# A change to a kernel

A Trainium2 kernel in Tile. Each change is traced through the code before it is run; then its result is given, and at the end why.

## The inputs

The reference program's inputs, by name, type and shape:

~~~text
L0_attn_x: float32 [4, 1024, 256]
L0_attn_w_qkv: float32 [768, 256]
L0_attn_w_proj: float32 [256, 256]
L0_attn_b_proj: float32 [256]
L0_attn_q_gamma: float32 [16]
L0_attn_q_beta: float32 [16]
L0_attn_k_gamma: float32 [16]
L0_attn_k_beta: float32 [16]
L0_ffn_w_gate: int32 [768, 256]
L0_ffn_w_up: int32 [768, 256]
L0_ffn_w_down: int32 [256, 768]
L1_attn_w_qkv: float32 [256, 768]
L1_attn_w_out: float32 [256, 256]
L1_attn_head_scales: float32 [8]
L1_ffn_norm_weight: float32 [256]
L1_ffn_router_weight: float32 [16, 256]
L1_ffn_router_bias: float32 [16]
L1_ffn_fc1_weight: float32 [12, 1024, 256]
L1_ffn_fc1_bias: float32 [12, 1024]
L1_ffn_fc2_weight: float32 [12, 256, 1024]
L1_ffn_fc2_bias: float32 [12, 256]
L1_ffn_constant_vectors: float32 [2, 256]
~~~

## The kernel

This version passes the check below. Parts that the changes do not touch are left out, as marked.

~~~python
from contextlib import ExitStack
import numpy as np
import concourse.bass as bass
import concourse.tile as tile
from concourse import mybir
from concourse._compat import with_exitstack
from concourse.masks import make_identity
F32 = mybir.dt.float32
BF16 = mybir.dt.bfloat16
I32 = mybir.dt.int32
AF = mybir.ActivationFunctionType
ALU = mybir.AluOpType
# ... lines 13 to 15 left out
P = 128
B, S, C = 4, 1024, 256
N = B * S
NT = N // P
TB = S // P
H0, D0, G0 = 16, 16, 4
H1, D1, G1 = 8, 32, 2
FF0 = 768
FF1, E, EM, CAP = 1024, 16, 12, 512
ECH = CAP // P
NSLOT = EM * CAP
ROW = C + 4
NEG = -1.0e30
@with_exitstack
def postln_layers_kernel(ctx: ExitStack, tc: tile.TileContext, a: dict, out: bass.AP):
    nc = tc.nc
    const = ctx.enter_context(tc.tile_pool(name="const", bufs=1))
    dram = ctx.enter_context(tc.tile_pool(name="dram", bufs=1, space=DRAM))
# ... lines 34 to 37 left out
    nc.gpsimd.affine_select(
        out=mask_w[:, 384:512],
        in_=mask_w[:, 384:512],
        pattern=[[-1, P]],
        compare_op=ALU.is_ge,
        fill=NEG,
        base=0,
        channel_multiplier=1,
# ... lines 46 to 48 left out
    nc.gpsimd.memset(neg_half, -0.5)
    ident_h = const.tile([P, P], BF16, name="ident_h")
    nc.vector.tensor_copy(ident_h, ident)
    ones_h = const.tile([P, P], BF16, name="ones_h")
# ... lines 53 to 59 stand in the diff
        out=before, in_=before, pattern=[[1, P]], compare_op=ALU.is_gt, fill=0.0, base=0, channel_multiplier=-1
    )
    ones = const.tile([P, P], F32, name="ones")
    nc.gpsimd.memset(ones, 1.0)
    eidx_i = const.tile([P, E], I32, name="eidx_i")
    nc.gpsimd.iota(eidx_i, pattern=[[1, E]], base=-E, channel_multiplier=0)
# ... lines 66 to 72 stand in the diff
    count = const.tile([P, E], F32, name="count")
    nc.gpsimd.memset(count, 0.0)
    spacer = const.tile([P, 1], F32, name="spacer")
    spacer2 = const.tile([P, 1], F32, name="spacer2")
    def transpose_to(dst, src, pool, name, copy):
# ... lines 78 to 81 left out
        copy(dst, pt[:, : n * P].rearrange("p (n q) -> p n q", n=n))
    def inv_std(work, var, n, name, rs=None):
        if rs is None:
            rs = work.tile([P, n], F32, tag="rstd", bufs=4, name=f"rs_{name}")
        nc.gpsimd.tensor_scalar(rs, var, 1e-5, None, ALU.add)
        nc.gpsimd.tensor_tensor(rs, rs, neg_half.to_broadcast([P, n]), ALU.pow)
        return rs
    def normalise(x, mean, rs):
        nc.vector.tensor_scalar(x, x, mean, rs, ALU.subtract, ALU.mult)
    with ExitStack() as main:
# ... lines 92 to 97 left out
        fa = only_first.enter_context(tc.tile_pool(name="fa", bufs=1, side="right"))
        ordered = ExitStack()
        ordered.enter_context(tc.manual_schedule())
        due = []
        now_at = [0]
        def later(n, fn):
            due.append((now_at[0] + n, fn))
# ... lines 105 to 110 left out
        def flush():
            while due:
                tick()
        def bank(name, big):
# ... lines 115 to 124 stand in the diff
        xin0 = [act.tile([P, 2, 256], F32, tag="pe", bufs=4, name=f"xin0_{j}") for j in range(4)]
        def load_xin0(j):
            nc.sync.dma_start(xin0[j], a["xT"][:, j * 256 : (j + 1) * 256].rearrange("(c p) n -> p c n", p=P))
        nc.sync.dma_start(w0[:, :, 0:256], w0_in[:, :, 0:256])
# ... lines 129 to 134 left out
        cosT = fa.tile([P, TB, D0], F32, tag="tmp", bufs=1, name="cosT")
        nc.scalar.dma_start(cosT, a["cos"].rearrange("(t p) d -> p t d", p=P))
        sinT = act.tile([P, TB, D0], F32, tag="q1", bufs=G1, name="sinT")
        nc.scalar.dma_start(sinT, a["sin"].rearrange("(t p) d -> p t d", p=P))
        gam = act.tile([P, 2, D0], F32, tag="avs", bufs=2, name="gam")
        nc.scalar.dma_start(gam.rearrange("p s d -> p (s d)"), a["gamma"].partition_broadcast(P))
        bet = act.tile([P, 2, D0], F32, tag="avs", bufs=2, name="bet")
        nc.scalar.dma_start(bet.rearrange("p s d -> p (s d)"), a["beta"].partition_broadcast(P))
        nc.scalar.activation(spacer, neg_half, AF.Sqrt, scale=-1.0)
        wsum0 = act.tile([P, 2, 16], F32, tag="hT", bufs=1, name="wsum0")
        def centre(pr):
            w4 = w0[:, :, pr * 256 : (pr + 1) * 256].rearrange("p c (h d) -> p c h d", h=16)
            nc.vector.tensor_reduce(wsum0, w4, AX.X, ALU.add)
# ... lines 148 to 153 stand in the diff
        for s in range(2):
            k = float(D0) ** -0.5 if s == 0 else 1.0
            c_, s_, b_ = [fa.tile([P, TB, D0], F32, name=f"rope_{n}_{s}") for n in ("gc", "gs", "bt")]
            x_ = fa.tile([P, TB, D0], F32, tag="tmpz", bufs=1, name=f"rope_x_{s}")
            for dst, vec, m in ((c_, gam, k * D0**0.5), (b_, bet, k)):
                nc.vector.tensor_tensor(dst, cosT, vec[:, s : s + 1, :].to_broadcast([P, TB, D0]), ALU.mult)
                nc.vector.tensor_scalar_mul(dst, dst, m)
            for dst, vec, m in ((s_, gam, k * D0**0.5), (x_, bet, k)):
                for to, of in swaps:
                    nc.vector.tensor_tensor(
                        dst[:, :, to], sinT[:, :, to], vec[:, s : s + 1, of].to_broadcast([P, TB, half]), ALU.mult
                    )
                nc.vector.tensor_scalar_mul(dst, dst, m)
            nc.vector.tensor_tensor(b_, b_, x_, ALU.add)
            gc.append(c_)
            gs.append(s_)
# ... lines 170 to 178 left out
        va0 = fa.tile([P, TB, H0, 32], F32, name="va0")
# ... lines 180 to 183 left out
        def project_qk(pr):
            b = 0
            xr = fa.tile([P, TB, 2, 8, D0], F32, tag="xr", bufs=1, name=f"xr_{b}_{pr}")
            ss = fa.tile([P, TB, 2, 8], F32, tag="ss", bufs=1, name=f"ss_{b}_{pr}")
            heads[b, pr] = (xr, ss)
            flat = ss.rearrange("p t s h -> p (t s h)")
            def roots(lo, hi):
                r = flat[:, lo:hi]
                nc.vector.tensor_scalar_add(r, r, D0 * 1e-6)
                nc.scalar.activation(r, r, AF.Sqrt)
                nc.vector.reciprocal(r, r)
            def piece(j, big):
                ps = bank(f"qk0_{b}_{pr}_{j}", big)
                for i in range(2):
                    for c in range(2):
                        nc.tensor.matmul(
                            ps[:, i * 256 : (i + 1) * 256],
                            xin0[j][:, c, i * P : (i + 1) * P],
                            w0[:, c, pr * 256 : (pr + 1) * 256],
                            start=c == 0,
                            stop=c == 1,
                        )
                sq = act.tile([P, 512], F32, tag="nmT", bufs=2, name=f"sq0_{b}_{pr}_{j}")
                nc.scalar.activation(sq, ps, AF.Square)
                nc.scalar.copy(xr[:, 2 * j : 2 * j + 2].rearrange("p t s h d -> p (t s h d)"), ps)
                def sums():
                    nc.vector.tensor_reduce(
                        flat[:, j * 32 : (j + 1) * 32], sq.rearrange("p (h d) -> p h d", d=D0), AX.X, ALU.add
                    )
                if pr:
                    later(1, sums)
                    if j == 3:
                        later(2, lambda: roots(0, 128))
                else:
                    sums()
                    if j % 2:
                        roots(j // 2 * 64, j // 2 * 64 + 64)
# ... lines 221 to 227 stand in the diff
                        nc.tensor.matmul(
                            ps[:, i * 256 : (i + 1) * 256],
                            xin[:, c, i * P : (i + 1) * P],
                            w0[:, c, 512:768],
# ... lines 232 to 237 stand in the diff
        for b in range(1, B):
            v_d[b] = dram.tile([P, TB * C], F32, name=f"v_d{b}")
            for pr in range(2):
                qk_d[b, pr] = dram.tile([P, TB * 256], F32, name=f"qk_d{b}{pr}")
                ss_d[b, pr] = dram.tile([P, TB * 16], F32, name=f"ss_d{b}{pr}")
        def half(ps, xin, i, cols):
            for c in range(2):
                nc.tensor.matmul(
                    ps[:, 0:256], xin[:, c, i * P : (i + 1) * P], w0[:, c, cols], start=c == 0, stop=c == 1
                )
        def stash_qk(b, pr):
            kept = {}
            def piece(j, i, big):
                if (j, i) == (0, 0):
# ... lines 252 to 258 stand in the diff
                nc.scalar.copy(x[:, i * 256 : (i + 1) * 256], ps[:, 0:256])
                if i == 0:
                    return
                def squares():
                    sq = act.tile([P, 512], F32, tag="q1", bufs=G1, name=f"sqs_{b}_{pr}_{j}")
                    nc.gpsimd.tensor_tensor(sq, x, x, ALU.mult)
                    ss = kept["ss"][:, j * 32 : (j + 1) * 32]
                    later(1, lambda: nc.vector.tensor_reduce(ss, sq.rearrange("p (h d) -> p h d", d=D0), AX.X, ALU.add))
                def store():
                    nc.sync.dma_start(qk_d[b, pr], kept["x"])
                    nc.sync.dma_start(ss_d[b, pr], kept["ss"])
                later(1, squares)
                if j == 3:
                    later(3, store)
            return [lambda big, j=j, i=i: piece(j, i, big) for j in range(4) for i in range(2)]
        def stash_v(b):
# ... lines 275 to 281 stand in the diff
                x = kept["x"]
                nc.scalar.copy(x[:, i * 256 : (i + 1) * 256], ps[:, 0:256])
                if i == 1:
                    later(1, lambda: nc.sync.dma_start(v_d[b][:, j * 512 : (j + 1) * 512], x))
            return [lambda big, j=j, i=i: piece(j, i, big) for j in range(4) for i in range(2)]
        def load_heads(b, pr):
            xr = fa.tile([P, TB, 2, 8, D0], F32, tag="xr", bufs=1, name=f"xr_{b}_{pr}")
            ss = fa.tile([P, TB, 2, 8], F32, tag="ss", bufs=1, name=f"ss_{b}_{pr}")
            heads[b, pr] = (xr, ss)
            flat = ss.rearrange("p t s h -> p (t s h)")
            nc.sync.dma_start(flat, ss_d[b, pr])
            nc.sync.dma_start(xr.rearrange("p t s h d -> p (t s h d)"), qk_d[b, pr])
            def roots(k):
                if k == 0:
                    nc.gpsimd.tensor_scalar(flat, flat, D0 * 1e-6, None, ALU.add)
                p = flat[:, 16 * k : 16 * k + 16]
                nc.gpsimd.tensor_tensor(p, p, neg_half.to_broadcast([P, 16]), ALU.pow)
            for k in range(8):
                later(1 + k, lambda k=k: roots(k))
        def load_v(b):
# ... lines 302 to 311 stand in the diff
                xr, ss = heads[b, g // 2]
                hs = slice(4 * (g % 2), 4 * (g % 2) + 4)
                def over_heads(v, ts):
                    return v[:, ts, :].unsqueeze(2).to_broadcast([P, 4, 4, v.shape[-1]])
                engines = engines or {(0, 0): nc.gpsimd, (1, 0): nc.gpsimd, (0, 1): nc.gpsimd, (1, 1): nc.gpsimd}
                def rotate(s, u):
                    eng, to_tok = engines[s, u], (self.tok, tokk)[s]
                    ts = slice(4 * u, 4 * u + 4)
                    x = xr[:, ts, s, hs, :]
                    if eng is nc.gpsimd:
                        y = fa.tile([P, 4, 4, D0], F32, tag="tmp", bufs=1, name=f"y0_{b}_{g}_{s}_{u}")
                    else:
                        y = act.tile([P, 4, 4, D0], F32, tag="q1", bufs=G1, name=f"y0_{b}_{g}_{s}_{u}")
                    pool, tag = (fa, "tmpz") if eng is nc.gpsimd else (act, "sg")
                    z = pool.tile([P, 4, 4, D0], F32, tag=tag, bufs=1, name=f"z0_{b}_{g}_{s}_{u}")
                    if (s, u) == (0, 0):
                        eng.memset(self.tok[:, :, :, 16:17], 0.0)
                    for to, of in swaps:
                        eng.tensor_tensor(z[:, :, :, to], x[:, :, :, of], over_heads(gs[s][:, :, to], ts), ALU.mult)
                        yield
                    eng.tensor_tensor(y, x, over_heads(gc[s], ts), ALU.mult)
                    yield
                    eng.tensor_tensor(y, y, z, ALU.add)
                    yield
                    eng.tensor_tensor(y, y, ss[:, ts, s, hs].unsqueeze(3).to_broadcast([P, 4, 4, D0]), ALU.mult)
                    yield
                    eng.tensor_tensor(to_tok[:, ts, :, 0:D0], y, over_heads(bt[s], ts), ALU.add)
                    yield
# ... lines 340 to 346 left out
            def rotate(self, n=None):
                while n is None or n > 0:
                    if next(self.left, self) is self:
                        return
                    n = n if n is None else n - 1
# ... lines 352 to 369 left out
            def close(self, u):
                ts = slice(4 * u, 4 * u + 4)
                nc.vector.tensor_tensor(
                    self.tok[:, ts, :, 16], self.part[:, ts, 0, :], self.part[:, ts, 1, :], ALU.min
                )
        class Attend:
# ... lines 376 to 391 left out
            def values(self, i):
# ... lines 393 to 430 left out
        def add_residual(b, t, ps, name):
            if t % 2 == 0:
                mvs[b] = act.tile([P, 2, 2], F32, tag="mv", bufs=4, name=f"mv_{name}_{b}_{t}")
            x, mv = xs[b, t], mvs[b]
            nc.vector.tensor_tensor(x, ps, x, ALU.add)
            st = act.tile([P, 6], F32, tag="bnst", bufs=4, name=f"st_{name}_{b}_{t}")
            nc.vector.bn_stats(st, x)
            nc.vector.bn_aggr(mv[:, t % 2], st)
            if t % 2:
                key = (b, t // 2)
                def root():
                    rs = inv_std(act, mv[:, :, 1], 2, f"{name}_{b}_{t}")
# ... lines 443 to 449 left out
                    def rows():
# ... lines 451 to 465 left out
        def out_project0(b):
            oTs = {}
            def turn(h, c, big):
                if c == 0:
                    oTs[h] = act.tile([P, 2, 512], F32, tag="hT", bufs=1, name=f"oTa0_{b}_{h}")
                pt = bank(f"pta0_{b}_{h}_{c}", big)
                for i in range(4):
                    nc.tensor.transpose(
                        pt[:, i * P : (i + 1) * P], oq0[b][:, 4 * h + i, c * P : (c + 1) * P], ident
                    )
                nc.scalar.copy(oTs[h][:, c, :], pt)
            def project(j, big):
                def oT(c, i):
                    t = (2 * j + i) % 4
                    return oTs[j // 2][:, c, t * P : (t + 1) * P]
                project_out(b, j, oT, w0p, "a0", big)
            out = []
            for h in range(2):
                out += [lambda big, h=h, c=c: turn(h, c, big) for c in range(2)]
                out += [lambda big, j=j: project(j, big) for j in (2 * h, 2 * h + 1)]
            return out
# ... lines 487 to 501 left out
        def ffn0(b):
            xT, hT = {}, {}
            def turn(j, big):
                xT[j] = turn_x(b, j, "f", big)
            def gate_up(j, f, big):
                if f == 0:
                    hT[j] = act.tile([P, FF0 // P, 256], F32, tag="hT", bufs=1, name=f"hT_{b}_{j}")
# ... lines 509 to 541 left out
        def late_tile(b, shape, dt, tag, bufs, name):
            if b < B - 2:
                return act.tile(shape, dt, tag=tag, bufs=1, name=name)
            return tail.tile(shape, dt, tag=tag, bufs=bufs, name=name)
        def route(b):
# ... lines 547 to 568 left out
            tu, lo = [[lambda big, j=j, f=f: f(j, big) for j in range(4)] for f in (turn, logits)]
            return tu, lo
        def dispatch(b, big, part=None):
            n = TB if part is None else TB // 2
            first = 0 if part is None else part * n
            name = f"{b}" if part is None else f"{b}{'ab'[part]}"
            v = {}
            def small(key, w=n, dt=F32):
                v[key] = act.tile([P, w], dt, tag=f"v_{key}", bufs=1, name=f"{key}_{name}")
                return v[key]
            def over_e(t):
                return t.unsqueeze(2).to_broadcast([P, n, E])
            def logits():
                return lgs[b][:, first : first + n, :]
            eidx_b = eidx.unsqueeze(1).to_broadcast([P, n, E])
            rows = slice(b * TB + first, b * TB + first + n)
            def choose(k):
# ... lines 586 to 592 stand in the diff
                        v[key] = act.tile([P, 2, n], F32, tag=f"v_{key}", bufs=1, name=f"{key}_{name}")
                g, i, o = v["g"][:, k], v["ei"][:, k], v["oh", k]
                nc.vector.tensor_reduce(g, lg, AX.X, ALU.max)
                nc.vector.tensor_tensor(o, lg, over_e(g), ALU.is_equal)
                nc.vector.tensor_tensor(o, o, eidx_b, ALU.mult)
                nc.vector.tensor_reduce(i, o, AX.X, ALU.min)
                nc.vector.tensor_tensor(o, eidx_b, over_e(i), ALU.is_equal)
                if k == 0:
                    nc.vector.scalar_tensor_tensor(lg, o, NEG, lg, ALU.mult, ALU.add)
                else:
                    nc.vector.tensor_tensor(v["w"][:, 1], g, v["g"][:, 0], ALU.subtract)
# ... lines 604 to 621 left out
                nc.tensor.matmul(pos, before, v["both"].rearrange("p t e -> p (t e)"), start=True, stop=False)
                nc.tensor.matmul(pos, ones, v["cum"].rearrange("p t e -> p (t e)"), start=False, stop=True)
            def places():
                nc.vector.tensor_copy(v["both"].rearrange("p t e -> p (t e)"), v["pos"])
# ... lines 626 to 629 left out
                    nc.vector.tensor_tensor(scr, v["both"], v["oh", k], ALU.mult)
# ... lines 631 to 638 left out
            def weights():
# ... lines 640 to 645 left out
                nc.vector.tensor_tensor(meta[:, :, 1], w[:, 0], w[:, 1], ALU.subtract)
                nc.vector.tensor_copy(meta[:, :, 2], w[:, 1])
            def shares():
                v["we"] = we = act.tile([P, n, 3], F32, tag="v_we", bufs=3, name=f"we_{name}")
                wo = v["oh", 1][:, :, 1:4]
                for k, t in enumerate((we, wo)):
                    nc.vector.tensor_tensor(
                        t, v["oh", k][:, :, 1:4], v["w"][:, k].unsqueeze(2).to_broadcast([P, n, 3]), ALU.mult
                    )
                nc.vector.tensor_tensor(we, we, wo, ALU.add)
                if b < B - 2:
                    v["cv"] = fa.tile([P, 2, C], F32, tag="xin", bufs=2, name=f"cv_{name}")
                else:
                    v["cv"] = cvs
                    return
# ... lines 661 to 667 stand in the diff
                nc.vector.scalar_tensor_tensor(
                    staged(t // 2)[:, t % 2, 0:C], xs[b, u], rrs[b][:, u : u + 1], nw, ALU.mult, ALU.mult
                )
            def ends(i):
                nc.vector.tensor_copy(staged(i)[:, :, C:ROW], v["meta"][:, 2 * i : 2 * i + 2, :])
            def send(t):
                for k in range(2):
                    nc.gpsimd.memset(spacer, 0.0)
                    ins = nc.gpsimd.indirect_dma_start(
                        out=disp_d,
                        out_offset=bass.IndirectOffsetOnAxis(ap=v["si"][:, k, t : t + 1], axis=0),
                        in_=v["st", t // 2][:, t % 2, :],
                        in_offset=None,
                    )
                    for other in sent:
                        tc.declare_no_dep(ins.ins, other, reason="different rows")
                    sent.append(ins.ins)
            def base(t, k):
# ... lines 686 to 707 left out
        sent, based = [], []
        must = mybir.DependencyInfo(mybir.DependencyClass.Sync, mybir.DependencyReason.DATA)
        def load_rows(e, dm):
            n = ECH if e else 1
            for c in range(0, ECH, n):
                lo = e * CAP + c * P
                ins = nc.sync.dma_start(
                    dm[:, c : c + n], disp_d[lo : lo + n * P, :].rearrange("(c p) d -> p c d", p=P)
                )
                for other in sent:
                    tc.add_manual_dep(ins.ins, other.name, must, reason="rows of all tokens")
        qTs, kTs, va1 = {}, {}, {}
        def project1(b):
# ... lines 721 to 728 left out
            def piece(j, s, big):
                ps = bank(f"p1_{b}_{j}_{s}", big)
                for i in range(2):
                    for c in range(2):
                        if s == 2:
                            lhs, rhs = xT[j][:, c, i * P : (i + 1) * P], w1v[:, c, :]
                        else:
                            lhs, rhs = (w1qf, w1k)[s][:, c, i * P : (i + 1) * P], xT[j][:, c, :]
                        nc.tensor.matmul(ps[:, i * 256 : (i + 1) * 256], lhs, rhs, start=c == 0, stop=c == 1)
                if s == 2:
                    nc.scalar.copy(va1[b][:, 2 * j : 2 * j + 2, :].rearrange("p t c -> p (t c)"), ps)
                else:
                    for g in range(G1):
                        to = (qTs, kTs)[s][b, g][:, j * 256 : (j + 1) * 256]
                        nc.scalar.copy(to, ps[:, g * 256 : (g + 1) * 256])
# ... lines 744 to 792 left out
        class Attend1:
            def __init__(self, m, oT):
                self.m, self.oT, self.b, self.g, self.pes = m, oT, m.b, m.g, {}
            def scores(self, i):
# ... lines 797 to 812 left out
                for hp in range(2):
# ... lines 814 to 816 left out
                    if kt >= 4 * qb:
                        d = pe[:, :, off : off + P]
                        nc.gpsimd.affine_select(
                            out=d,
                            in_=d,
                            pattern=[[0, 2], [1, P]],
                            compare_op=ALU.is_ge,
                            fill=0.0,
                            base=0,
                            channel_multiplier=-1,
# ... lines 827 to 829 left out
            def values(self, i):
# ... lines 831 to 847 left out
                if kt == 4 * qb + 3:
# ... lines 849 to 854 left out
                    def divide(k):
                        q = slice(k * P, (k + 1) * P)
                        nc.vector.reciprocal(rc[:, q], rc[:, q])
                        to = self.oT[:, self.g, qb * 512 + k * P : qb * 512 + (k + 1) * P]
# ... lines 859 to 861 left out
        groups = {}
        oq0, oT1, ends = {}, {}, {}
        def first_units(b):
            oq0[b] = act.tile([P, TB, C], F32, tag="oq", bufs=2, name=f"oq0_{b}")
            last = None
            for g in range(G0):
# ... lines 868 to 905 left out
                last = at
# ... lines 907 to 910 left out
        def second_units(b):
# ... lines 912 to 919 left out
            last, to_turn = None, []
            for n in many:
# ... lines 922 to 937 left out
                last = sc
# ... lines 939 to 945 left out
        def weave(units, n, pieces, big, mid=(), at=0, side=(), side_at=0, rate=1):
            mid, side = list(mid), list(side)
            done, total = 0, len(pieces) + len(mid)
            for u, _ in enumerate(units):
# ... lines 950 to 953 left out
                if u >= at and mid:
                    mid.pop(0)(big)
                    done += 1
                    continue
                left = len(pieces)
                while left and (done < total * (u + 1) // n):
                    pieces.pop(0)(big)
                    done, left = done + 1, left - 1
            for piece in pieces:
                piece(big)
                tick()
            for step in side:
                step()
                tick()
        def straight(pieces):
# ... lines 969 to 980 stand in the diff
        groups[0].turn(0, 0, big=True)
        groups[0].turn(1, 0, big=True)
        values0[3](False)
        groups[1] = Maxima(0, 1)
        b0p = wp.tile([P, C], F32, name="b0p")
        nc.sync.dma_start(b0p, a["b0p"].partition_broadcast(P))
        w0p = wp.tile([P, 2, C], F32, name="w0p")
        nc.sync.dma_start(w0p, a["w0p"].rearrange("(c p) f -> p c f", p=P))
        def dequant(src, name, n, scale):
            w = wp.tile([P, n, 2 * FF0 // n], F32, name=name)
            parts = []
            def load():
                wi = act.tile([P, n, 2 * FF0 // n], I32, tag="hT", bufs=1, name=f"{name}_i")
                nc.sync.dma_start(wi, a[src].rearrange("(c p) f -> p c f", p=P))
                parts.append(wi.rearrange("p c f -> p (c f)"))
# ... lines 996 to 1036 left out
        def empty_slots(e):
# ... lines 1038 to 1043 left out
            elif e < EM:
                to = disp_d[e * CAP : (e + 1) * CAP, :].rearrange("(c p) d -> p c d", p=P)
# ... lines 1046 to 1054 left out
        for k, i in enumerate((0, 2, 4, 6, 1, 3, 5, 7, *range(8, 16))):
# ... lines 1056 to 1063 left out
            if k == 8:
                groups[0].close(0)
                second = project_qk(1)
            if k == 10:
                groups[0].turn(0, 0, name="a")
            if k >= 12:
                groups[1].turn((k - 12) // 2, k % 2, big=True)
            if 8 <= k < 12:
                second.pop(0)(True)
            else:
                early.pop(0)(False)
        prep = [lambda t=t: load_x(0, t) for t in range(TB)] + [lambda: geometric(0), lambda: geometric(1), router]
        prep += [lambda: empty_slots(-1)] + [lambda: None] * 3 + [lambda e=e: empty_slots(e) for e in range(EM + 1)]
        wg, steps = dequant("wg", "wg", 2, 1.0 / 127.0)
        prep += steps
        wu, steps = dequant("wu", "wu", 2, 0.5 / 127.0)
        prep += steps
# ... lines 1081 to 1087 stand in the diff
            return out + [lo[0], tu[1], wait, lo[1], tu[2], wait, lo[2], tu[3], wait, lo[3]]
        cut = 19
        weave(
# ... lines 1091 to 1108 stand in the diff
                64,
                second_end(b - 1) + ffn[cut:] + project1(b),
                False,
                [lambda big, b=b: load_heads(b + 2, 0)] if b + 2 < B else (),
# ... lines 1113 to 1116 left out
        only_first.close()
        mw = ctx.enter_context(tc.tile_pool(name="mw", bufs=1, side="right"))
        tail = ctx.enter_context(tc.tile_pool(name="tail", bufs=1, side="right"))
        def load_expert(e, engine):
            f1 = mw.tile([P, 2, FF1], F32, tag="f1", bufs=2, name=f"f1_{e}")
            nc.sync.dma_start(f1, a["fc1"][e].rearrange("(c p) f -> p c f", p=P))
            f2 = mw.tile([P, FF1 // P, C], F32, tag="f2", bufs=2, name=f"f2_{e}")
            engine.dma_start(f2, a["fc2"][e].rearrange("(c p) f -> p c f", p=P))
            return f1, f2
        loaded = [load_expert(e, nc.sync) for e in range(2)]
# ... lines 1127 to 1134 left out
        proj, out3, (tu, lo) = project1(3), out_project1(3), route(3)
# ... lines 1136 to 1174 left out
        for u, _ in enumerate(second_units(3)):
# ... lines 1176 to 1178 left out
        for _ in range(3):
# ... lines 1180 to 1186 left out
        lo[2](True)
        tu[3](True)
        lo[3](True)
        assert not due
        steps, rows, ends_, sends, sums = dispatch(3, True, 1)
        for step in sends3[1:] + steps[:5] + rows[:1] + steps[5:] + ends_ + rows[1:] + sends:
            step()
        nc.scalar.activation(spacer2, ones[:, 0:1], AF.Gelu)
        dm0 = tail.tile([P, ECH, ROW], F32, name="dm0")
# ... lines 1196 to 1217 stand in the diff
            transpose_to(
                dmT[:, c, :].rearrange("p (n q) -> p n q", n=ECH),
# ... lines 1220 to 1227 stand in the diff
                for c in range(2):
                    nc.tensor.matmul(
                        ph[:, i * CAP : (i + 1) * CAP],
                        f1[:, c, (f + i) * P : (f + i + 1) * P],
                        dmT[:, c, :],
                        start=c == 0,
                        stop=c == 1,
                    )
            for i in range(2):
# ... lines 1237 to 1250 stand in the diff
                in_=yo[:, c, :],
                in_offset=None,
                compute_op=ALU.add,
            )
            for other in added[e + 1]:
                tc.declare_no_dep(ins.ins, other, reason="different rows")
# ... lines 1257 to 1301 stand in the diff
    half = D0 // 2
    inv_freq = f(1.0) / np.power(f(10000.0), np.arange(half, dtype=f) / f(half))
    ang = np.outer(np.arange(S, dtype=f), inv_freq).astype(f)
    cos, sin = np.cos(ang).astype(f), np.sin(ang).astype(f)
# ... lines 1306 to 1309 left out
    w0 = np.concatenate([w0[:, k : k + C // 2] for k in (0, C, C // 2, C + C // 2)] + [w0[:, 2 * C :]], 1)
# ... lines 1311 to 1349 left out
    out = nc.dram_tensor("out_0", (N, C), F32, kind="ExternalOutput").ap()
# ... lines 1351 to 1354 left out
~~~

## The check

Each version is built for the chip and then run in the instruction-level simulator with its race detector on. The run must end, and the outputs must be finite and agree with the reference within bounds. A version can fail by a data race, a semaphore race, a deadlock, NaN or inf, wrong values, a read of memory that it has not written, or a refusal by the build. The simulator fills memory that was never written with NaN and refuses most reads of bytes that still belong to an earlier tile. Tile gives a tile its slot at its first write; tiles of one tag take their slots in the order in which the code first writes them, while other ready work may be reordered; a deadlock over slots is found when the kernel is built. The race detector takes semaphore waits and drains, with what follows from them, as order. Queue order serves between TensorE's matmuls and transposes, except in the row-tile case below; on another engine it does not order a compute instruction's write after an earlier compute instruction's read, whatever the distance. It also counts as data races, when nothing orders them, two engines on one PSUM bank and 32-partition quadrant, reads included; two matmuls from different row tiles of one tiling mode into one bank and quadrant; and two Pool instructions in which different Q7 cores both read or both write the same 16 partitions, the cores being counted from each operand's start partition. A wait on an engine's compute instruction covers its earlier compute instructions. Most reads of SBUF or PSUM bytes last written under another tensor's name are refused, padding included.

## Change 1, to the kernel above

~~~diff
--- before.py
+++ after.py
@@ -53,7 +53,7 @@
     nc.gpsimd.memset(ones_h, 1.0)
     disp_d = dram.tile([NSLOT + 2 * N, ROW], F32, name="disp_d")
     acc_d = dram.tile([N + CAP, C], F32, name="acc_d")
-    acc_rows = acc_d[0:N, :].rearrange("(p t) d -> p t d", t=NT)
+    acc_rows = acc_d[0:N, :].rearrange("(t p) d -> p t d", p=P)
     before = const.tile([P, P], F32, name="before")
     nc.gpsimd.memset(before, 1.0)
     nc.gpsimd.affine_select(
@@ -66,7 +66,7 @@
     eidx = const.tile([P, E], F32, name="eidx")
     nc.vector.tensor_copy(eidx, eidx_i)
     tok_i = const.tile([P, NT], I32, name="tok_i")
-    nc.gpsimd.iota(tok_i, pattern=[[1, NT]], base=0, channel_multiplier=NT)
+    nc.gpsimd.iota(tok_i, pattern=[[P, NT]], base=0, channel_multiplier=1)
     none_f = const.tile([P, 2, NT], F32, name="none_f")
     for k in range(2):
         nc.vector.tensor_scalar_add(none_f[:, k], tok_i, float(NSLOT + k * N))
@@ -115,10 +115,21 @@
             if big:
                 return ps_s.tile([P, 512], F32, tag="s", name=name)
             return ps_m.tile([P, 512], F32, tag="m", name=name)
-        def load_xin(b, j, name):
+        xin_next = [(b, j, "v") for b in (2, 3) for j in range(4)]
+        xin_next += [(b, j, f"k{pr}") for b in range(1, B) for pr in range(2) for j in range(4)]
+        xin_next += [(1, j, "v") for j in range(4)]
+        xin_here = []
+        def load_ahead():
+            b, j, name = xin_next.pop(0)
             t = fa.tile([P, 2, 256], F32, tag="xin", bufs=2, name=f"xin{name}_{b}_{j}")
             lo = b * S + j * 256
             nc.sync.dma_start(t, a["xT"][:, lo : lo + 256].rearrange("(c p) n -> p c n", p=P))
+            xin_here.append(((b, j, name), t))
+        def take_xin(b, j, name):
+            key, t = xin_here.pop(0)
+            assert key == (b, j, name)
+            if xin_next and not xin_here:
+                load_ahead()
             return t
         w0 = fa.tile([P, 2, 3 * C], F32, name="w0")
         w0_in = a["w0qkv"].rearrange("(c p) f -> p c f", p=P)
@@ -148,6 +159,7 @@
             nc.vector.tensor_scalar_mul(wsum0, wsum0, -1.0 / D0)
             nc.vector.tensor_tensor(w4, w4, wsum0.unsqueeze(3).to_broadcast([P, 2, 16, D0]), ALU.add)
         centre(0)
+        centre(1)
         half = D0 // 2
         swaps = ((slice(0, half), slice(half, D0)), (slice(half, D0), slice(0, half)))
         gc, gs, bt = [], [], []
@@ -221,7 +233,7 @@
             return [lambda big, j=j: piece(j, big) for j in range(4)]
         def project_v(b):
             def piece(j, big):
-                xin = load_xin(b, j, "v") if b else xin0[j]
+                xin = take_xin(b, j, "v") if b else xin0[j]
                 ps = bank(f"v0_{b}_{j}", big)
                 for i in range(2):
                     for c in range(2):
@@ -232,6 +244,8 @@
                             start=c == 0,
                             stop=c == 1,
                         )
+                if b and xin_next:
+                    load_ahead()
                 nc.scalar.copy(va0[:, 2 * j : 2 * j + 2, :, 0:D0], ps.rearrange("p (t h d) -> p t h d", t=2, h=H0))
             return [lambda big, j=j: piece(j, big) for j in range(4)]
         qk_d, ss_d, v_d = {}, {}, {}
@@ -252,7 +266,7 @@
                     kept["x"] = act.tile([P, TB * 256], F32, tag="va1", bufs=1, name=f"xs_{b}_{pr}")
                     kept["ss"] = act.tile([P, TB * 16], F32, tag="k1", bufs=G1, name=f"sss_{b}_{pr}")
                 if i == 0:
-                    kept["in"] = load_xin(b, j, f"k{pr}")
+                    kept["in"] = take_xin(b, j, f"k{pr}")
                 ps = bank(f"qk0_{b}_{pr}_{j}_{i}", big)
                 half(ps, kept["in"], i, slice(pr * 256, (pr + 1) * 256))
                 x = kept["x"][:, j * 512 : (j + 1) * 512]
@@ -275,7 +289,7 @@
             kept = {}
             def piece(j, i, big):
                 if i == 0:
-                    kept["in"] = load_xin(b, j, "v")
+                    kept["in"] = take_xin(b, j, "v")
                     kept["x"] = act.tile([P, 512], F32, tag="nmT", bufs=2, name=f"vs_{b}_{j}")
                 ps = bank(f"v0_{b}_{j}_{i}", big)
                 half(ps, kept["in"], i, slice(512, 768))
@@ -302,10 +316,9 @@
             def piece(j):
                 x = fa.tile([P, 2, 256], F32, tag="xin", bufs=2, name=f"vl_{b}_{j}")
                 nc.sync.dma_start(x.rearrange("p c n -> p (c n)"), v_d[b][:, j * 512 : (j + 1) * 512])
-                nc.scalar.copy(
-                    va0[:, 2 * j : 2 * j + 2, :, 0:D0], x.rearrange("p t (h d) -> p t h d", h=H0)
-                )
-            return [lambda big, j=j: piece(j) for j in range(4)]
+                to = va0[:, 2 * j : 2 * j + 2, :, 0:D0]
+                later(2, lambda: nc.scalar.copy(to, x.rearrange("p t (h d) -> p t h d", h=H0)))
+            return [lambda j=j: piece(j) for j in range(4)]
         class Maxima:
             def __init__(self, b, g, engines=None):
                 self.b, self.g, self.tok = b, g, tokq[g % 2]
@@ -586,7 +599,7 @@
                 assert (b, (first + n) // 2 - 1) in routed
                 lg = logits()
                 if k == 0:
-                    t = late_tile(b, [P, 2, ROW], F32, "xn", 12, f"oh_{name}").rearrange("p i d -> p (i d)")
+                    t = late_tile(b, [P, 2, ROW], F32, "xn", 10, f"oh_{name}").rearrange("p i d -> p (i d)")
                     for i, key in enumerate((("oh", 0), ("oh", 1), "both", "cum")):
                         v[key] = t[:, i * n * E : (i + 1) * n * E].rearrange("p (t e) -> p t e", t=n)
                     for key in ("g", "ei", "pk", "keep", "w", "step", "at"):
@@ -661,7 +674,7 @@
                 nc.sync.dma_start(v["cv"].rearrange("p k c -> p (k c)"), a["cv"].partition_broadcast(P))
             def staged(i):
                 if ("st", i) not in v:
-                    v["st", i] = late_tile(b, [P, 2, ROW], F32, "xn", 12, f"row_{name}_{i}")
+                    v["st", i] = late_tile(b, [P, 2, ROW], F32, "xn", 10, f"row_{name}_{i}")
                 return v["st", i]
             def row(t):
                 u = first + t
@@ -969,12 +982,15 @@
             for k, piece in enumerate(pieces):
                 piece(k % 3 != 0)
                 tick()
-        straight(project_qk(0))
+        load_ahead()
+        first = project_qk(0)
+        straight(first[:2])
         groups[0] = Maxima(
             0, 0, {(0, 0): nc.gpsimd, (1, 0): nc.vector, (1, 1): nc.gpsimd, (0, 1): nc.gpsimd}
         )
+        groups[0].rotate(12)
+        straight(first[2:])
         groups[0].rotate()
-        centre(1)
         values0 = project_v(0)
         for k in range(3):
             values0[k](k != 2)
@@ -1081,7 +1097,8 @@
         wd, steps = dequant("wd", "wd", 6, 1.0 / 127.0)
         prep += steps
         def first_end(b):
-            return [lambda big: ends[b](big)] + out_project0(b)
+            out = out_project0(b)
+            return out[:2] + [lambda big: ends[b](big)] + out[2:]
         def second_end(b):
             tu, lo = route(b)
             out = [wait] * 3 + out_project1(b) + [wait, tu[0], wait]
@@ -1091,18 +1108,19 @@
             first_units(0), 64, early + stash, False, [lambda big: load_heads(1, 0)], 30, [f for f in prep if f], 0
         )
         flush()
+        load_ahead()
         load_heads(1, 1)
         for t in range(TB):
             load_x(1, t)
         weave(first_units(1), 64, project_v(1) + first_end(0) + ffn0(0) + project1(0), False, [lambda big: load_heads(2, 0)], 30)
         for b in (1, 2):
             ffn = ffn0(b)
-            ends_b = first_end(b)
             weave(
                 second_units(b - 1),
                 29,
-                ends_b[:1] + load_v(b + 1) + [lambda big, b=b: load_heads(b + 1, 1)] + ends_b[1:] + ffn[:cut],
+                first_end(b) + ffn[:cut],
                 True,
+                side=load_v(b + 1) + [lambda b=b: load_heads(b + 1, 1)],
             )
             weave(
                 first_units(b + 1),
@@ -1196,22 +1214,67 @@
         load_rows(0, dm0)
         for step in sums3[1:] + sums:
             step()
-        ordered.close()
     ps_big = ctx.enter_context(tc.tile_pool(name="ps_ph", bufs=2, space=PSUM))
     ps_av = ctx.enter_context(tc.tile_pool(name="ps_py", bufs=2, space=PSUM))
     ps_m = ctx.enter_context(tc.tile_pool(name="ps_pt", bufs=2, space=PSUM))
     mo = ctx.enter_context(tc.tile_pool(name="mo", bufs=1))
+    GRP = 4
+    stored, normed = [], []
+    def load_result(t0):
+        x = mo.tile([P, GRP, C], F32, tag="xo", bufs=NT // GRP, name=f"xo_{t0}")
+        ins = nc.sync.dma_start(x, acc_rows[:, t0 : t0 + GRP, :])
+        for other in added[EM - 1]:
+            tc.add_manual_dep(ins.ins, other.name, must, reason="the experts' rows")
+        return x
+    def moments(x, mv, name):
+        st = mo.tile([P, 6], F32, tag="bnst", bufs=4, name=f"st_o_{name}")
+        nc.vector.bn_stats(st, x)
+        nc.vector.bn_aggr(mv, st)
+    def statistics(x, t0):
+        mv = mo.tile([P, GRP, 2], F32, tag="mvo", bufs=4, name=f"mvo_{t0}")
+        for t in range(GRP):
+            moments(x[:, t], mv[:, t], t0 + t)
+        rs = inv_std(mo, mv[:, :, 1], GRP, f"o_{t0}")
+        sh = mo.tile([P, GRP], F32, tag="sho", bufs=4, name=f"sho_{t0}")
+        nc.gpsimd.tensor_scalar(sh, mv[:, :, 0], -1.0, None, ALU.mult)
+        nc.gpsimd.tensor_tensor(sh, sh, rs, ALU.mult)
+        normed.append((x, mv, rs, sh, t0))
+    def finish():
+        x, mv, rs, sh, t0 = normed.pop(0)
+        for t in range(GRP):
+            if t == GRP - 1:
+                normalise(x[:, t], mv[:, t, 0:1], rs[:, t : t + 1])
+            else:
+                nc.scalar.activation(x[:, t], x[:, t], AF.Identity, bias=sh[:, t : t + 1], scale=rs[:, t : t + 1])
+        to = out[t0 * P : (t0 + GRP) * P, :].rearrange("(t p) d -> p t d", p=P)
+        stored.append(nc.sync.dma_start(to, x).ins)
+    def fill_empty(e, dm):
+        one = mo.tile([P, ROW], F32, name="one")
+        ins = nc.sync.dma_start(one, disp_d[e * CAP, :].partition_broadcast(P))
+        for other in sent:
+            tc.add_manual_dep(ins.ins, other.name, must, reason="rows of all tokens")
+        to, gap, to_i = [mo.tile([P, ECH], dt, name=n) for n, dt in (("to", F32), ("gap", F32), ("to_i", I32))]
+        first = mo.tile([P, 1], F32, name="first")
+        nc.vector.tensor_copy(first, one[:, C + 3 : C + 4].bitcast(I32))
+        nc.vector.tensor_scalar(first, first, float(N - 1), None, ALU.min)
+        nc.vector.tensor_copy(to, dm[:, :, C + 3].bitcast(I32))
+        nc.vector.tensor_scalar(gap, to, float(N), None, ALU.is_ge)
+        for c in range(ECH):
+            nc.vector.scalar_tensor_tensor(
+                dm[:, c, : C + 3], one[:, : C + 3], gap[:, c : c + 1], dm[:, c, : C + 3], ALU.mult, ALU.add
+            )
+        away = mo.tile([P, ECH], F32, name="away")
+        nc.vector.tensor_scalar(away, to, first, -1.0, ALU.subtract, ALU.mult)
+        nc.vector.tensor_tensor(away, away, gap, ALU.mult)
+        nc.vector.tensor_tensor(to_i, to, away, ALU.add)
+        return to_i
     added = [[]]
-    rows = [dm0]
-    for e in range(EM):
-        f1, f2 = loaded[e]
+    rows, dmTs, ws = {0: dm0}, {}, {}
+    def turn_rows(e):
         dm = rows[e]
-        dmT = mo.tile([P, 2, CAP], F32, tag="dmT", bufs=2, name=f"dmT_{e}")
-        hT = mo.tile([P, FF1 // P, CAP], F32, tag="hTm", bufs=2, name=f"hTm_{e}")
-        if e + 1 < EM:
-            rows.append(mo.tile([P, ECH, ROW], F32, tag="dm", bufs=2, name=f"dm_{e + 1}"))
-            load_rows(e + 1, rows[-1])
-        w = mo.tile([P, ECH], F32, tag="w", bufs=2, name=f"w_{e}")
+        pool, tag = (mo, dict(tag="dmT", bufs=2)) if e else (tail, {})
+        dmTs[e] = dmT = pool.tile([P, 2, CAP], F32, name=f"dmT_{e}", **tag)
+        ws[e] = w = mo.tile([P, ECH], F32, tag="w", bufs=2, name=f"w_{e}")
         nc.vector.scalar_tensor_tensor(w, dm[:, :, C], float(e - EM), dm[:, :, C + 1], ALU.is_equal, ALU.mult)
         nc.vector.tensor_tensor(w, w, dm[:, :, C + 2], ALU.add)
         for c in range(2):
@@ -1220,8 +1283,26 @@
                 lambda i: dm[:, i, c * P : (c + 1) * P],
                 ps_m,
                 f"ptd_{e}_{c}",
-                nc.any.tensor_copy if e else nc.scalar.copy,
+                nc.scalar.copy,
             )
+    turn_rows(0)
+    for e in range(EM):
+        last = e == EM - 1
+        f1, f2 = loaded[e]
+        dm, dmT = rows[e], dmTs[e]
+        hT = mo.tile([P, FF1 // P, CAP], F32, tag="hTm", bufs=2, name=f"hTm_{e}")
+        if last:
+            xl = mo.tile([P, ECH, C], F32, name="xl")
+            for c in range(ECH):
+                ins = nc.gpsimd.indirect_dma_start(
+                    out=xl[:, c, :],
+                    out_offset=None,
+                    in_=acc_d,
+                    in_offset=bass.IndirectOffsetOnAxis(ap=to_i[:, c : c + 1], axis=0),
+                )
+                for other in added[e]:
+                    tc.add_manual_dep(ins.ins, other.name, must, reason="the same rows")
+            xo = [load_result(t0) for t0 in range(0, NT, GRP)]
         for f in range(0, FF1 // P, 2):
             ph = ps_big.tile([P, S], F32, tag="big", name=f"ph_{e}_{f}")
             for i in range(2):
@@ -1237,14 +1318,41 @@
                 nc.scalar.activation(
                     hT[:, f + i, :], ph[:, i * CAP : (i + 1) * CAP], AF.Gelu, bias=b1[:, e, f + i : f + i + 1]
                 )
+            if f == 0 and not last:
+                if 0 < e:
+                    loaded.append(load_expert(e + 1, nc.scalar))
+                rows[e + 1] = mo.tile([P, ECH, ROW], F32, tag="dm", bufs=2, name=f"dm_{e + 1}")
+                load_rows(e + 1, rows[e + 1])
+        if e == EM - 2:
+            to_i = fill_empty(e + 1, rows[e + 1])
+        for k in range(6 if last else 0):
+            statistics(xo[k], k * GRP)
+            if k:
+                finish()
         yo = mo.tile([P, ECH, C], F32, tag="yo", bufs=2, name=f"yo_{e}")
         added.append([])
         for c in range(ECH):
+            if c == ECH - 1 and not last:
+                turn_rows(e + 1)
             py = ps_av.tile([P, 512], F32, tag="av", name=f"py_{e}_{c}")
             for f in range(FF1 // P):
                 nc.tensor.matmul(py[:, :C], hT[:, f, c * P : (c + 1) * P], f2[:, f, :], start=f == 0, stop=f == FF1 // P - 1)
+            w = ws[e][:, c : c + 1]
             nc.vector.tensor_tensor(yo[:, c, :], py[:, :C], b2[:, e, :], ALU.add)
-            nc.vector.tensor_scalar_mul(yo[:, c, :], yo[:, c, :], w[:, c : c + 1])
+            if last:
+                x = xl[:, c, :]
+                nc.vector.scalar_tensor_tensor(x, yo[:, c, :], w, x, ALU.mult, ALU.add)
+                mv = mo.tile([P, 2], F32, tag="mvl", bufs=2, name=f"mvl_{c}")
+                moments(x, mv, f"l{c}")
+                rs = inv_std(mo, mv[:, 1:2], 1, f"l_{c}")
+                normalise(x, mv[:, 0:1], rs)
+                if c < 2:
+                    statistics(xo[6 + c], (6 + c) * GRP)
+                    finish()
+                if c == 1:
+                    finish()
+                continue
+            nc.vector.tensor_scalar_mul(yo[:, c, :], yo[:, c, :], w)
             ins = nc.gpsimd.indirect_dma_start(
                 out=acc_d,
                 out_offset=bass.IndirectOffsetOnAxis(ap=dm[:, c, C + 3 : C + 4].bitcast(I32), axis=0),
@@ -1257,45 +1365,19 @@
             for other in added[e] if e else based:
                 tc.add_manual_dep(ins.ins, other.name, must, reason="the same rows")
             added[e + 1].append(ins.ins)
-        if e + 2 < EM:
-            loaded.append(load_expert(e + 2, nc.scalar))
-    GRP = 4
-    xo = []
-    for t0 in range(0, NT, GRP):
-        x = mo.tile([P, GRP, C], F32, tag="xo", bufs=NT // GRP, name=f"xo_{t0}")
-        ins = nc.sync.dma_start(x, acc_rows[:, t0 : t0 + GRP, :])
+    for c in range(ECH):
+        ins = nc.gpsimd.indirect_dma_start(
+            out=out,
+            out_offset=bass.IndirectOffsetOnAxis(ap=to_i[:, c : c + 1], axis=0),
+            in_=xl[:, c, :],
+            in_offset=None,
+        )
+        for other in stored:
+            tc.add_manual_dep(ins.ins, other.name, must, reason="the rows' last form")
         for other in added[EM]:
-            tc.add_manual_dep(ins.ins, other.name, must, reason="all experts' rows")
-        xo.append(x)
-    done = []
-    def finish(x, mv, rs, sh, t0):
-        last = t0 + GRP == NT
-        for t in range(GRP):
-            if t == GRP - 1 or (last and t % 2):
-                normalise(x[:, t], mv[:, t, 0:1], rs[:, t : t + 1])
-            else:
-                nc.scalar.activation(x[:, t], x[:, t], AF.Identity, bias=sh[:, t : t + 1], scale=rs[:, t : t + 1])
-            if t % 2 and last:
-                lo = t0 + t - 1
-                eng = nc.sync if t == 1 else nc.scalar
-                eng.dma_start(out[lo * P : (lo + 2) * P, :].rearrange("(t p) d -> p t d", p=P), x[:, t - 1 : t + 1])
-        if not last:
-            nc.sync.dma_start(out[t0 * P : (t0 + GRP) * P, :].rearrange("(t p) d -> p t d", p=P), x)
-    for k, x in enumerate(xo):
-        t0 = k * GRP
-        mv = mo.tile([P, GRP, 2], F32, tag="mvo", bufs=4, name=f"mvo_{t0}")
-        for t in range(GRP):
-            st = mo.tile([P, 6], F32, tag="bnst", bufs=4, name=f"st_o_{t0 + t}")
-            nc.vector.bn_stats(st, x[:, t])
-            nc.vector.bn_aggr(mv[:, t], st)
-        rs = inv_std(mo, mv[:, :, 1], GRP, f"o_{t0}")
-        sh = mo.tile([P, GRP], F32, tag="sho", bufs=4, name=f"sho_{t0}")
-        nc.gpsimd.tensor_scalar(sh, mv[:, :, 0], -1.0, None, ALU.mult)
-        nc.gpsimd.tensor_tensor(sh, sh, rs, ALU.mult)
-        done.append((x, mv, rs, sh, t0))
-        if len(done) > 1:
-            finish(*done.pop(0))
-    finish(*done.pop())
+            tc.declare_no_dep(ins.ins, other, reason="different rows, or the same values")
+        added[EM].append(ins.ins)
+    ordered.close()
 def _arrays(i):
     f = np.float32
     x = np.asarray(i["L0_attn_x"]).reshape(N, C)
~~~

### Trace

1. Hunks in order.
- `acc_rows` becomes `(t p)` and `tok_i` becomes p + 128·t: row numbering of `acc_d`.
- `load_xin` becomes `xin_next`/`load_ahead`/`take_xin`: tag `xin`, 2 slots.
- `centre(1)` moves up: `w0[:, :, 256:512]`, `wsum0` (tag `hT`).
- The second closure over `piece(j, big)` with `va0` gains a `load_ahead()`; both stash closures use `take_xin`.
- `load_v` defers its copy by `later(2, ...)`.
- Tag `xn` in `tail`: 12 to 10 slots.
- `project_qk(0)` is split, with `Maxima(0, 0)` and `rotate(12)` in the middle: `xr`, `ss`.
- `first_end` reorders `ends[b]` behind two `turn` pieces: `oq0`.
- An extra `load_ahead()`; `load_v` and `load_heads` move to `side`.
- The expert loop is now in `manual_schedule`; new `fill_empty`, `xl`, gathers, final scatter into `out`.

2. Prefetch bookkeeping. The list holds 8 + 24 + 4 = 36 entries. The first `load_ahead()` loads (2,0,v). Each `take_xin` pops one, finds `xin_here` empty and loads the next, so the held tile and one more are live: 2 slots. Taking entry 32, (3,3,k1), loads (1,0,v). After `flush()` the extra call loads (1,1,v). In `project_v(1)`: j=0 takes (1,0), `xin_here` still holds (1,1), and after the matmuls loads (1,2) into the slot of (1,0); j=1 loads (1,3); j=2 and j=3 find `xin_next` empty. All 36 are consumed. The order of `early + stash`, which the assert tests, is left out.

3. Does (1,0,v) or (1,1,v) block another `xin` tile? `cv` uses tag `xin` for b < 2 inside `dispatch`, which follows `route(b)`; `route(0)` is called in `second_end(0)`, a weave after `project_v(1)` has released all four. `vl` tiles come in the loop over b, later as well. With `later(2)`, `vl_0` is copied two ticks after its load, and `vl_2` needs that slot two side steps after. The body of `tick` and the side stepping in `weave` are left out; the load runs on SyncE and the copy on ScalarE, so the load can wait for the release.

4. `centre(1)` reads `w0[:, :, 256:512]`. The printed load covers `0:256` only; the lines after it, before `cosT`, are left out, so the position of the second load cannot be fixed here.

5. Split projection. `first = project_qk(0)` allocates `xr` and `ss`. Piece j writes `xr[:, 2j:2j+2]` and `flat[:, 32j:32j+32]`; a token tile t spans 2·8 = 16 columns of `flat`. Pieces 0 and 1 write t = 0..3 and `roots(0, 64)` finishes them. One `rotate(s, u)` yields 2 + 1 + 1 + 1 + 1 = 6 times, so `rotate(12)` runs exactly two (s, u) steps. They are safe only if both have u = 0 (`ts = 0:4`). The default dict lists (0,0), (1,0) first, and so does the dict passed here: `{(0, 0), (1, 0), (1, 1), (0, 1)}`. The construction of `self.left` is left out; 12 matches the two u = 0 steps. Step (1,0) runs on VectorE with `y` in tag `q1` (bufs G1 = 2, one held by `sinT`, already read out into `gs`) and `z` in `sg`; pieces 2 and 3 use `nmT`, so no slot cycle arises.

6. `first_end`. `out[:2]` is `turn(0, 0)` and `turn(0, 1)`, which read `oq0[b][:, 0:4]`, tokens 0..511. `ends[b]` now follows them. If `ends[b]` only completes the last query block of the last group, tiles 0..3 are already written; `turn(1, ·)`, reading tiles 4..7, still follows it. Its body is left out, so this stays open.

7. Row numbering. Old: `tok_i` = 32p + t with `acc_rows` `(p t)`. New: row t·128 + p in both `acc_rows` and `tok_i`, and `out[t0*P:...]` `(t p)` is the same row. The range is still 0..4095, so `none_f` = 6144 + 4096k + tok stays below 6144 + 8192 rows. An `acc_d` index is now a valid `out` row, which the final scatter needs.

8. `fill_empty(11, dm_11)`. `one` is slot row 11·512 = 5632 broadcast, ordered after all of `sent` by `must`. `to` is the index column converted to fp32; `gap` = 1 where it is ≥ 4096, the spare rows of `acc_d` (N + CAP rows). For a gap slot `away` = (to − first)·(−1)·1 and `to_i` = first, at most 4095; for a filled slot `away` = 0. Values stay below 2^24, and the Trainium skill page "VectorE: DVE Perf Modes" gives integer exactness in that range. Columns `: C + 3` of a gap slot become `one` + old content, which equals `one` if `empty_slots` wrote zeros; that body is left out. `turn_rows(11)` is issued at c = 3 of e = 10, after the fill, so `dmT_11` and `w_11` see the filled rows.

9. Last expert. `added[11]` holds the four scatter-adds of expert 10, each of which waited on those of expert 9, down to `based`. The gathers into `xl` and each `load_result` (`added[EM - 1]`) wait on them by `must`. A token routed to expert 11 is first stored without that share by `finish`, then overwritten by the final scatter, which waits on all of `stored`. Counts: `statistics` k = 0..5 with 5 `finish`; c = 0 adds one of each, c = 1 adds one `statistics` and two `finish`: 8 and 8, so `normed` never pops empty. At most two groups plus one `rs_l` are live against `rstd` 4, `mvo` 4, `sho` 4.

10. Repeated indices in the final scatter. Gap slots all name row `first`. The Trainium skill page "DMA: Bandwidth & Descriptors" warns that with a repeated destination one writer's data lands; here all writers carry the same gathered row and same input, so any winner is right. Across the four DMAs the same row of `out` can be written twice under `declare_no_dep(..., "different rows, or the same values")`. These writes are truly unordered whenever gaps fall in more than one chunk c, or slot 0 (c = 0, p = 0) and a gap in c = 3 both name `first`. With 8192 picks over 16 experts the mean load is 512 = CAP, so gaps depend on the data. The earlier scatters sent empty slots to spare rows, described as different rows. How the detector treats the declared pair, the Trainium skill does not say.

11. Slots in the ordered expert loop. `load_expert(e + 1)` at e, f = 0 takes the slots of expert e − 1, whose last readers were issued in trip e − 1; from e = 2 on `dm_{e+1}` takes that of `dm_{e-1}`, last read by its scatters. `w_{e+1}` and `dmT_{e+1}` coexist only with those of e. `dmT_0` adds 2·512·4 = 4096 B to `tail`, while `xn` drops 2·2080 = 4160 B; `mo` gains `xl` 4096 B and `one` 1040 B. The total cannot be formed. Whether 10 `xn` slots suffice depends on step lists for b = 2, 3 that are left out. `tail.tile` after `main` closes is valid, since `tail` belongs to `ctx`.

12. Weighing. No fault is certain from the printed lines. Among the open points: `centre(1)` against its load, `rotate(12)` order, `ends[b]` position, `xn` at 10, and the duplicate-row writes of step 10, a possible DRAM race. The riskiest new access traced to a close is the final scatter over rows stored by `finish`, closed by `for other in stored: tc.add_manual_dep(...)`. The forecast is a pass, with a data race on `out` as the likeliest alternative.

Verdict before the run: it passes the check (chance of passing: 62 in 100).

### Result

The version failed with a data race.

~~~text
RaceCondition: Single-core race (core 0)
WRITE(out_0) without proper synchronization with prior op WRITE(out_0) that updates DMASW0_49 to 240, but this WRITE only waited on DMASW0_49 >= 224. Both are SDMA packets (numbered per (queue, engine) ring, over the whole run, in the order their producers registered them): prior is packet #112 on SWDGE queue 0 (qPoolDynamic) engine 0; current is packets on SWDGE queue 0 (qPoolDynamic) engines 8,9,10,11,12,13,14,15 (#114 on engine 0): one is a single packet on engine 0 and the other is sprayed over several engines, of which that one is not known to move, alone, the bytes both touch, so no ring [cut]
Prior Instruction I-19751 :  PL DMACopy wait:S[DMAHW0_49]>=480 out=[dt.float32@out_0_set:[[256, 4096], [1, 256]]] in=[dt.float32@xl_19423_set:[[1024, 128], [1, 256]], dt.int32@to_i_19335_set:[[4, 128], [1, 1]], R[Pool_last_index_19749]] queue=qPoolDynamic mode=Copy oob_is_err=True cce_op=AluOpType.bypass single_packet=False ant_dge_precooked=False  update:S[DMASW0_49]+=16
Current Instruction I-19757 :  PL DMACopy out=[dt.float32@out_0_set:[[256, 4096], [1, 256]]] in=[dt.float32@xl_19423_set+512:[[1024, 128], [1, 256]], dt.int32@to_i_19335_set+2:[[4, 128], [1, 1]], R[Pool_last_index_19755]] queue=qPoolDynamic mode=Copy oob_is_err=True cce_op=AluOpType.bypass single_packet=False ant_dge_precooked=False  update:S[DMASW2_49]+=16
~~~

## Trying a fix

Step 10 found it: I-19751 is the scatter of c = 0, I-19757 that of c = 2 (`xl` +512, `to_i` +2). The latter waits for DMASW0_49 >= 224, the former's update reaches 240. The message is cut after "no ring". Each scatter must await its predecessors.

~~~diff
--- before.py
+++ after.py
@@ -1376,5 +1376,5 @@
             tc.add_manual_dep(ins.ins, other.name, must, reason="the rows' last form")
         for other in added[EM]:
-            tc.declare_no_dep(ins.ins, other, reason="different rows, or the same values")
+            tc.add_manual_dep(ins.ins, other.name, must, reason="the empty slots' row")
         added[EM].append(ins.ins)
     ordered.close()
~~~

With `must`, each of the four scatters waits for the full completion of the earlier ones in `added[EM]`, a list that is empty before c = 0, so no cycle arises and no space is added. The open risk is the repeat of row `first` inside one DMA, which no wait can order; its writers carry equal bytes, so values hold unless the detector compares a DMA with itself. The scatter of c = 3 and the comparison of values had not yet been checked. A pass is likely. Chance of passing: 82 in 100.

The patched version passed the check.

The patched version passed, which bears out the cause; it was not run on a chip. For the check the patch cures the fault: each scatter into `out` waits for the earlier ones, and the rest of the change stays. It gives up the overlap among those four scatters. A repeat of `first` inside one DMA remains. The forecast's "equal bytes" rests on `empty_slots`, whose body is left out.

## Why change 1 failed

The check takes semaphore waits and drains as order, and the queue that the four scatters share does not order one's write after another's write. The Trainium skill page "DMA: Bandwidth & Descriptors" agrees: a later DMA of one queue may finish its write before an earlier one. Before the change, plain stores wrote `out`, each to its own rows. Both writers carry equal values if `empty_slots` writes zeros, which is left out.

On a chip. Only the checker objects to this; by the code and the pages no harm to the result on a chip follows (not run).

The trace in hindsight. Step 10 found the kind of pair: "These writes are truly unordered whenever gaps fall in more than one chunk c, or slot 0 (c = 0, p = 0) and a gap in c = 3 both name `first`". The reported pair is c = 0 with c = 2: slot 0 can meet a gap in any later chunk, not only in c = 3. The step then left open how the detector treats a declared pair, although the check lists what counts as order, and a declaration or equal values are not in it.

Step 12 listed this as "a possible DRAM race" and named a data race on `out` as the likeliest alternative to a pass. It called the scatter against `stored` the riskiest new access traced to a close. That access was closed, while scatter against scatter was left open. The patched version adds only that missing wait, and it passed. The counts in steps 2, 9 and 11 hold on recount.

To carry over. When a change makes several indirect scatters able to name the same destination row and marks them with `declare_no_dep`, check whether any index can repeat across the DMAs. If it can, neither the declaration nor equal values give an order for the check, which asks for one that follows, directly or through other waits, from the earlier DMA's completion.
